# A change to a kernel

A Trainium2 kernel in Tile for eight cores. Each change is traced through the code before it is run; then its result is given, and at the end why.

## The inputs

From the reference program:

~~~python
kernel_name = 'mk_prb_d1_jaxref_r8_18aa20'
~~~

The reference program's inputs, by name, type and shape, before any split over the cores:

~~~text
L0_attn_x: bfloat16 [2, 1024, 256]
L0_attn_wq_down: bfloat16 [256, 192]
L0_attn_wq_nope: bfloat16 [192, 2048]
L0_attn_wq_rope: bfloat16 [192, 1024]
L0_attn_wkv_down: bfloat16 [256, 64]
L0_attn_wv_up: bfloat16 [64, 3072]
L0_attn_wk_nope: bfloat16 [64, 2048]
L0_attn_wk_rope: bfloat16 [64, 1024]
L0_attn_wo: bfloat16 [3072, 256]
L0_ffn_gate_w: bfloat16 [32, 256]
L0_ffn_w_gate_proj: bfloat16 [32, 96, 256]
L0_ffn_w_up_proj: bfloat16 [32, 96, 256]
L0_ffn_w_down_proj: bfloat16 [32, 256, 96]
~~~

## The kernel

This version passes the check below.

~~~python
import numpy as np
import ml_dtypes
import concourse.bass as bass
import concourse.tile as tile
from concourse import mybir
from concourse.kernels.custom_comms.mesh import tile_mesh_allgather_device, tile_mesh_alltoall_device
BF = mybir.dt.bfloat16
F32 = mybir.dt.float32
ACT = mybir.ActivationFunctionType
ALU = mybir.AluOpType
AX = mybir.AxisListType
ET = mybir.EngineType
G4 = ("core_b", "hbm")
CORES = [list(range(8))]
def input_shard_spec():
    return {
        "L0_attn_x": ("core_a", None, None),
        "L0_attn_wq_nope": (None, G4),
        "L0_attn_wq_rope": (None, G4),
        "L0_attn_wv_up": (None, G4),
        "L0_attn_wk_nope": (None, G4),
        "L0_attn_wk_rope": (None, G4),
        "L0_attn_wo": (G4, None),
        "L0_ffn_w_gate_proj": (G4, None, None),
        "L0_ffn_w_up_proj": (G4, None, None),
        "L0_ffn_w_down_proj": (G4, None, None),
    }
def _tables():
    inv = 1.0 / 10000.0 ** (np.arange(0, 64, 2, dtype=np.float32) / np.float32(64))
    fr = np.outer(np.arange(1024, dtype=np.float32), inv).astype(np.float32)
    c = np.cos(fr).T
    s = np.sin(fr).T
    cos = np.concatenate([c, c, c, c], 0)
    sin = np.concatenate([-s, s, -s, s], 0)
    return cos.astype(ml_dtypes.bfloat16), sin.astype(ml_dtypes.bfloat16)
def _consts():
    k = np.zeros((128, 288), np.float32)
    k[:, 0:128] = np.eye(128)
    k[:, 128:256] = 0.25 * np.eye(128)
    for r in range(8):
        for p in range(16):
            k[r * 16 + p, 256 + (r // 4) * 16 + p] = 1.0
    return k.astype(ml_dtypes.bfloat16)
def kernel(tc, ins, outs):
    nc = tc.nc
    out = outs[0]
    x = ins["L0_attn_x"]
    SCALE = 1.0 / 192.0**0.5
    RLO, RHI = 1e-30, 1e25
    cos_np, sin_np = _tables()
    cos_d = nc.inline_tensor(cos_np, name="ropecos")
    sin_d = nc.inline_tensor(sin_np, name="ropesin")
    k_d = nc.inline_tensor(_consts(), name="kconsts")
    with (
        tc.tile_pool(name="cst", bufs=1) as cp,
        tc.tile_pool(name="wrk", bufs=3) as wp,
        tc.tile_pool(name="pss", bufs=2, space=bass.MemoryType.PSUM) as psS,
        tc.tile_pool(name="psa", bufs=2, space=bass.MemoryType.PSUM) as psA,
        tc.tile_pool(name="psb", bufs=2, space=bass.MemoryType.PSUM) as psB,
        nc.allow_non_contiguous_dma(reason="weight layouts"),
    ):
        def big():
            return psS.tile([128, 1024], F32, name="s")
        def pa(dt=F32):
            return psA.tile([128, 512 if dt == F32 else 1024], dt, name="a")
        def pb(dt=F32):
            return psB.tile([128, 512 if dt == F32 else 1024], dt, name="b")
        xs = cp.tile([128, 8, 256], BF, name="xs")
        xv = x[0].rearrange("(j p) c -> p j c", p=128)
        nc.sync.dma_start(out=xs[:, 0:4, :], in_=xv[:, 0:4, :])
        nc.sync.dma_start(out=xs[:, 4:8, :], in_=xv[:, 4:8, :])
        kc = cp.tile([128, 288], BF, name="kc")
        nc.scalar.dma_start(out=kc[:], in_=k_d[:, :])
        ident = kc[:, 0:128]
        qident = kc[:, 128:256]
        sel = kc[:, 256:288]
        wqd = cp.tile([128, 2, 192], BF, name="wqd")
        nc.scalar.dma_start(out=wqd[:], in_=ins["L0_attn_wq_down"].rearrange("(h c) r -> c h r", c=128))
        wkn = cp.tile([64, 512], BF, name="wkn")
        nc.gpsimd.dma_start(out=wkn[:], in_=ins["L0_attn_wk_nope"][:, :])
        gw = cp.tile([32, 256], BF, name="gw")
        nc.gpsimd.dma_start(out=gw[:], in_=ins["L0_ffn_gate_w"][:, :])
        wqn = cp.tile([96, 2, 512], BF, name="wqn")
        nc.scalar.dma_start(out=wqn[:], in_=ins["L0_attn_wq_nope"].rearrange("(h r) n -> r h n", r=96))
        wg = cp.tile([128, 6, 256], BF, name="wg")
        wu = cp.tile([128, 6, 256], BF, name="wu")
        nc.sync.dma_start(out=wg[:], in_=ins["L0_ffn_w_gate_proj"].rearrange("e i c -> (e i) c").rearrange("(p k) c -> p k c", k=6))
        wqr = cp.tile([96, 2, 256], BF, name="wqr")
        nc.sync.dma_start(out=wqr[:], in_=ins["L0_attn_wq_rope"].rearrange("(h r) n -> r h n", r=96))
        wkvd = cp.tile([128, 2, 2, 64], BF, name="wkvd")
        nc.sync.dma_start(out=wkvd[:, :, 0, :], in_=ins["L0_attn_wkv_down"].rearrange("(h c) r -> c h r", c=128))
        wkr = cp.tile([64, 256], BF, name="wkr")
        nc.gpsimd.dma_start(out=wkr[:], in_=ins["L0_attn_wk_rope"][:, :])
        nc.sync.dma_start(out=wu[:], in_=ins["L0_ffn_w_up_proj"].rearrange("e i c -> (e i) c").rearrange("(p k) c -> p k c", k=6))
        cosT = cp.tile([128, 1024], BF, name="cosT")
        sinT = cp.tile([128, 1024], BF, name="sinT")
        nc.sync.dma_start(out=cosT[:], in_=cos_d[:, :])
        nc.sync.dma_start(out=sinT[:], in_=sin_d[:, :])
        wd = cp.tile([128, 2, 8, 96], BF, name="wd")
        for hh in range(2):
            nc.sync.dma_start(out=wd[:, hh, :, :], in_=ins["L0_ffn_w_down_proj"][:, hh * 128:(hh + 1) * 128, :].rearrange("e c i -> c e i"))
        wvu = cp.tile([64, 768], BF, name="wvu")
        nc.gpsimd.dma_start(out=wvu[:], in_=ins["L0_attn_wv_up"][:, :])
        wo = cp.tile([96, 8, 256], BF, name="wo")
        nc.sync.dma_start(out=wo[:], in_=ins["L0_attn_wo"].rearrange("(n d) c -> d n c", d=96))
        eps = cp.tile([128, 8], F32, name="eps")
        nc.gpsimd.memset(eps[:], 1e-5)
        mhalf = cp.tile([128, 8], F32, name="mhalf")
        nc.gpsimd.memset(mhalf[:], -0.5)
        va = cp.tile([128, 8, 65], BF, name="va")
        nc.gpsimd.memset(va[:, :, 64:65], 1.0)
        pid = nc.vector.partition_id()
        loc0 = nc.vector.snap((pid % 4) * 8)
        st = cp.tile([128, 8, 6], F32, name="st")
        mv = cp.tile([128, 8, 2], F32, name="mv")
        rstd = cp.tile([128, 8], F32, name="rstd")
        nbias = cp.tile([128, 8], F32, name="nbias")
        xn = cp.tile([128, 8, 256], BF, name="xn")
        xnT = cp.tile([128, 2, 1024], BF, name="xnT")
        wqdT = cp.tile([96, 2, 256], BF, name="wqdT")
        gwT = cp.tile([128, 2, 32], BF, name="gwT")
        wknT = cp.tile([128, 4, 64], BF, name="wknT")
        chT = cp.tile([128, 4, 256], BF, name="chT")
        bq = cp.tile([128, 2, 2, 2, 64], BF, name="bq")
        wqrP = cp.tile([128, 2, 256], BF, name="wqrP")
        wkrP = cp.tile([64, 4, 2, 32], BF, name="wkrP")
        wkrS = cp.tile([64, 2, 2, 32], BF, name="wkrS")
        wqrS = cp.tile([128, 2, 128], BF, name="wqrS")
        wgT = cp.tile([128, 6, 2, 2, 128], BF, name="wgT")
        wgTf = wgT[:].rearrange("p a b k e -> p (a b k) e")
        wdT = cp.tile([128, 6, 256], BF, name="wdT")
        wvT = cp.tile([96, 2, 4, 64], BF, name="wvT")
        wvo = cp.tile([128, 2, 256], BF, name="wvo")
        latT = cp.tile([128, 1024], BF, name="latT")
        KT = cp.tile([128, 4, 1024], BF, name="KT")
        QT = cp.tile([128, 4, 1024], BF, name="QT")
        hT = cp.tile([128, 6, 1024], BF, name="hT")
        wexp = cp.tile([128, 1024], BF, name="wexp")
        vcopy = lambda o, i: nc.vector.tensor_copy(out=o, in_=i)
        acopy = lambda o, i: nc.scalar.copy(o, i)
        with tc.manual_schedule(engines={ET.PE, ET.Activation, ET.Pool, ET.DVE}):
            def bn(j):
                nc.vector.bn_stats(out=st[:, j, :], in_=xs[:, j, :])
            def ag(j):
                nc.vector.bn_aggr(out=mv[:, j, :], in_=st[:, j, :])
            def rs_(hf):
                sl = slice(4 * hf, 4 * hf + 4)
                nc.gpsimd.tensor_tensor(out=rstd[:, sl], in0=mv[:, sl, 1], in1=eps[:, sl], op=ALU.add)
                nc.gpsimd.tensor_tensor(out=rstd[:, sl], in0=rstd[:, sl], in1=mhalf[:, sl], op=ALU.pow)
            def xtrans(hf, ev):
                pt = pa(BF)
                for ch in range(2):
                    for jj in range(4):
                        nc.tensor.transpose(pt[:, ch * 512 + jj * 128: ch * 512 + (jj + 1) * 128], xn[:, 4 * hf + jj, ch * 128:(ch + 1) * 128], ident)
                ev(xnT[:, :, hf * 512:(hf + 1) * 512], pt[:].rearrange("p (a b) -> p a b", a=2))
            blocks = [(w, ch, k) for k in range(6) for w in range(2) for ch in range(2)]
            def wtrans(n0, ev):
                pt = pb(BF)
                for n in range(8):
                    w, ch, k = blocks[n0 + n]
                    nc.tensor.transpose(pt[:, n * 128:(n + 1) * 128], (wg, wu)[w][:, k, ch * 128:(ch + 1) * 128], ident)
                ev(wgTf[:, n0:n0 + 8, :], pt[:].rearrange("p (a b) -> p a b", a=8))
            def wdtrans(k0, nk, ev):
                pt = pb(BF)
                for k in range(nk):
                    for hh in range(2):
                        nc.tensor.transpose(pt[:, k * 256 + hh * 128:k * 256 + (hh + 1) * 128], wd[:, hh, :, :].rearrange("p e (i k) -> p (e i) k", k=6)[:, :, k0 + k], ident)
                ev(wdT[:, k0:k0 + nk, :], pt[:, 0:nk * 256].rearrange("p (a b) -> p a b", a=nk))
            junk = cp.tile([128, 512], BF, name="junk")
            nc.vector.memset(junk[:], 0.0)
            pj = big()
            for i in range(9):
                nc.tensor.matmul(pj[:, 0:512], junk[:, 0:128], junk[:], start=True, stop=True)
            bn(0)
            bn(1)
            for j in range(2, 8):
                ag(j - 2)
                bn(j)
                if j == 5:
                    rs_(0)
            ag(6)
            ag(7)
            rs_(1)
            nc.gpsimd.tensor_copy(out=wkvd[:, :, 1, :], in_=wkvd[:, :, 0, :])
            for j in range(2):
                wv_ = wkr[:].rearrange("p (h f j) -> p h f j", h=4, j=2)[:, :, :, j]
                nc.gpsimd.tensor_copy(out=wkrP[:, :, j, :], in_=wv_)
                nc.gpsimd.tensor_copy(out=wkrS[:, :, 1 - j, :], in_=wv_[:, 0:2, :])
            ptw = pb(BF)
            for ch in range(2):
                for q in range(2):
                    nc.tensor.transpose(ptw[0:96, (q * 2 + ch) * 128:(q * 2 + ch + 1) * 128], wqd[:, ch, q * 96:(q + 1) * 96], ident)
            acopy(wqdT[:].rearrange("p a b -> p (a b)"), ptw[0:96, 0:512])
            ptn = pa(BF)
            for h in range(4):
                nc.tensor.transpose(ptn[:, h * 64: (h + 1) * 64], wkn[:, h * 128:(h + 1) * 128], ident[0:64, 0:64])
            for ch in range(2):
                nc.tensor.transpose(ptn[:, 256 + ch * 32: 256 + ch * 32 + 32], gw[:, ch * 128:(ch + 1) * 128], ident[0:32, 0:32])
            acopy(wknT[:].rearrange("p a b -> p (a b)"), ptn[:, 0:256])
            acopy(gwT[:].rearrange("p a b -> p (a b)"), ptn[:, 256:320])
            for hf in range(2):
                for j in range(4 * hf, 4 * hf + 4):
                    nc.vector.tensor_scalar(xn[:, j, :], xs[:, j, :], mv[:, j, 0:1], rstd[:, j:j + 1], ALU.subtract, ALU.mult)
            pc = big()
            for h in range(4):
                for q in range(2):
                    nc.tensor.matmul(pc[:, h * 256:(h + 1) * 256], wqn[:, q, h * 128:(h + 1) * 128], wqdT[:, q, :], start=q == 0, stop=q == 1)
            acopy(chT[:], pc[:].rearrange("p (a b) -> p a b", a=4))
            xtrans(0, acopy)
            xtrans(1, vcopy)
            pr = pb()
            for ch in range(2):
                for q in range(2):
                    nc.tensor.matmul(pr[:, ch * 256:(ch + 1) * 256], wqdT[:, q, ch * 128:(ch + 1) * 128], wqr[:, q, :], start=q == 0, stop=q == 1)
            for j in range(2):
                acopy(wqrP[:].rearrange("p a (h j f) -> p (a h) j f", h=4, j=2)[:, :, j, :],
                      pr[:].rearrange("p (ah f j) -> p ah f j", ah=8, j=2)[:, :, :, j])
                vcopy(wqrS[:].rearrange("p a (h j f) -> p a h j f", h=2, j=2)[:, :, :, 1 - j, :],
                      pr[:].rearrange("p (a h f j) -> p a h f j", a=2, h=4, j=2)[:, :, 0:2, :, j])
        with tc.manual_schedule(engines={ET.Pool}):
            pb_ = pa()
            for h in range(4):
                for ch in range(2):
                    o = ch * 256 + (h // 2) * 128 + (1 - h % 2) * 64
                    nc.tensor.matmul(pb_[:, o:o + 64], chT[:, h, ch * 128:(ch + 1) * 128], wknT[:, h, :], start=True, stop=True)
            def unit(u):
                J, k = 1 - u // 6, u % 6
                js = slice(J * 512, (J + 1) * 512)
                pg = pa()
                pu = pb()
                for ch in range(2):
                    nc.tensor.matmul(pg[:], wgT[:, k, 0, ch, :], xnT[:, ch, js], start=ch == 0, stop=ch == 1)
                for ch in range(2):
                    nc.tensor.matmul(pu[:], wgT[:, k, 1, ch, :], xnT[:, ch, js], start=ch == 0, stop=ch == 1)
                th = wp.tile([128, 512], F32, name="th", bufs=3)
                sg = wp.tile([128, 512], BF, name="sg", bufs=3)
                uw = wp.tile([128, 512], BF, name="uw", bufs=8)
                nc.scalar.activation(th[:], pg[:], ACT.Tanh, scale=0.5)
                nc.vector.scalar_tensor_tensor(out=sg[:], in0=th[:], scalar=1.0, in1=pg[:], op0=ALU.add, op1=ALU.mult)
                nc.vector.tensor_tensor(out=uw[:], in0=pu[:], in1=sg[:], op=ALU.mult)
                (nc.vector if u > 9 else nc.gpsimd).tensor_tensor(out=hT[:, k, js], in0=uw[:], in1=wexp[:, js], op=ALU.mult)
            pk = big()
            pl = pa()
            for J in range(2):
                for ch in range(2):
                    nc.tensor.matmul(pk[:, J * 512:(J + 1) * 512], wkvd[:, ch, :, :].rearrange("p a b -> p (a b)"), xnT[:, ch, J * 512:(J + 1) * 512], start=ch == 0, stop=ch == 1)
            for j in range(8):
                for ch in range(2):
                    nc.tensor.matmul(pl[:, j * 32:(j + 1) * 32], xnT[:, ch, j * 128:(j + 1) * 128], gwT[:, ch, :], start=ch == 0, stop=ch == 1)
            wtrans(0, acopy)
            lg = cp.tile([128, 8, 32], F32, name="lg")
            vcopy(lg[:].rearrange("p a b -> p (a b)"), pl[:, 0:256])
            acopy(latT[:], pk[:])
            acopy(bq[:].rearrange("p a b c d -> p (a b c d)"), pb_[:])
            ropes = {}
            def rope_start(which, pair, t2eng=None):
                pp = big()
                for J in range(2):
                    o = pp[:, J * 512:(J + 1) * 512]
                    if which == "k":
                        nc.tensor.matmul(o, wkrP[:, 2 * pair:2 * pair + 2, :, :].rearrange("p a b c -> p (a b c)"), latT[0:64, J * 512:(J + 1) * 512], start=True, stop=True)
                    else:
                        for ch in range(2):
                            nc.tensor.matmul(o, wqrP[:, ch, pair * 128:(pair + 1) * 128], xnT[:, ch, J * 512:(J + 1) * 512], start=ch == 0, stop=ch == 1)
                raw = wp.tile([128, 1024], BF, name="raw")
                acopy(raw[:], pp[:])
                sw = wp.tile([128, 1024], BF, name="sw")
                for a in range(4 if pair else 0):
                    b = a ^ 1
                    nc.sync.dma_start(out=sw[b * 32:(b + 1) * 32, :], in_=raw[a * 32:(a + 1) * 32, :])
                t2 = wp.tile([128, 1024], BF, name="t2")
                ropes[which, pair] = (raw, sw, t2)
            def rope_sw(which):
                pp = big()
                for J in range(2):
                    o = pp[:, J * 512:(J + 1) * 512]
                    if which == "k":
                        nc.tensor.matmul(o, wkrS[:].rearrange("p a b c -> p (a b c)"), latT[0:64, J * 512:(J + 1) * 512], start=True, stop=True)
                    else:
                        for ch in range(2):
                            nc.tensor.matmul(o, wqrS[:, ch, :], xnT[:, ch, J * 512:(J + 1) * 512], start=ch == 0, stop=ch == 1)
                raw, sw, t2 = ropes[which, 0]
                ropes[which, 0] = (raw, pp, t2)
            def rope_t2(which, pair, eng):
                raw, sw, t2 = ropes[which, pair]
                eng.tensor_tensor(out=t2[:], in0=sw[:], in1=sinT[:], op=ALU.mult)
            def rope_mul(which, pair):
                raw, sw, t2 = ropes[which, pair]
                t1 = wp.tile([128, 1024], BF, name="t1")
                nc.vector.tensor_tensor(out=t1[:], in0=raw[:], in1=cosT[:], op=ALU.mult)
                ropes[which, pair] = (t1, sw, t2)
            def rope_end(which, pair):
                dst = KT if which == "k" else QT
                t1, sw, t2 = ropes[which, pair]
                for q in range(2):
                    s = slice(q * 64, (q + 1) * 64)
                    nc.vector.tensor_tensor(out=dst[s, 2 * pair + q, :], in0=t1[s, :], in1=t2[s, :], op=ALU.add)
            def qabs(pair):
                pp = big()
                for J in range(2):
                    for ch in range(2):
                        nc.tensor.matmul(pp[:, J * 512:(J + 1) * 512], bq[:, ch, pair, :, :].rearrange("p a b -> p (a b)"), xnT[:, ch, J * 512:(J + 1) * 512], start=ch == 0, stop=ch == 1)
                acopy(QT[64:128, 2 * pair, :], pp[64:128, :])
                acopy(QT[0:64, 2 * pair + 1, :], pp[0:64, :])
            def latcopy(h, eng):
                lo = 64 if h % 2 == 0 else 0
                eng.tensor_copy(out=KT[lo:lo + 64, h, :], in_=latT[lo:lo + 64, :])
            top = cp.tile([128, 8, 8], F32, name="top")
            for j in range(8):
                nc.vector.max(out=top[:, j, :], in_=lg[:, j, :])
            lgl = cp.tile([128, 8, 8], F32, name="lgl")
            vcopy(lgl[:], lg[:, :, bass.ds(loc0, 8)])
            dt_ = cp.tile([128, 8, 16], F32, name="dt_")
            mx = top[:, :, 0:1].broadcast_to([128, 8, 8])
            nc.vector.tensor_tensor(out=dt_[:, :, 0:8], in0=top[:], in1=mx, op=ALU.subtract)
            nc.vector.tensor_tensor(out=dt_[:, :, 8:16], in0=lgl[:], in1=mx, op=ALU.subtract)
            ex = cp.tile([128, 8, 16], F32, name="ex")
            nc.scalar.activation(ex[:], dt_[:], ACT.Exp)
            rope_start("q", 0)
            rope_sw("q")
            msk = cp.tile([128, 8, 8], F32, name="msk")
            nc.vector.tensor_tensor(out=msk[:], in0=lgl[:], in1=top[:, :, 7:8].broadcast_to([128, 8, 8]), op=ALU.is_ge)
            latcopy(0, nc.vector)
            sm = cp.tile([128, 8], F32, name="sm")
            nc.vector.tensor_reduce(out=sm[:], in_=ex[:, :, 0:8], axis=AX.X, op=ALU.add)
            nc.vector.tensor_tensor(out=msk[:], in0=msk[:], in1=ex[:, :, 8:16], op=ALU.mult)
            nc.vector.reciprocal(out=sm[:], in_=sm[:])
            latcopy(1, nc.gpsimd)
            latcopy(2, nc.gpsimd)
            latcopy(3, nc.gpsimd)
            nc.vector.scalar_tensor_tensor(out=msk[:], in0=msk[:], scalar=0.5, in1=sm[:].unsqueeze(2).broadcast_to([128, 8, 8]), op0=ALU.mult, op1=ALU.mult)
            wrep = cp.tile([128, 64, 16], BF, name="wrep")
            vcopy(wrep[:], msk[:].rearrange("p a b -> p (a b)").unsqueeze(2).broadcast_to([128, 64, 16]))
            wtrans(8, acopy)
            rope_t2("q", 0, nc.vector)
            rope_mul("q", 0)
            rope_start("k", 0)
            pt = pa(BF)
            for j in range(8):
                nc.tensor.transpose(pt[:, j * 128:(j + 1) * 128], wrep[:, j * 8:(j + 1) * 8, :].rearrange("p a b -> p (a b)"), ident)
            acopy(wexp[:], pt[:])
            rope_sw("k")
            rope_t2("k", 0, nc.vector)
            wtrans(16, acopy)
            rope_mul("k", 0)
            qabs(0)
            rope_end("k", 0)
            pv = pa()
            for i in range(8):
                for ch in range(2):
                    nc.tensor.matmul(pv[:, i * 64:(i + 1) * 64], xnT[:, ch, i * 128:(i + 1) * 128], wkvd[:, ch, 0, :], start=ch == 0, stop=ch == 1)
            acopy(va[:, :, 0:64], pv[:].rearrange("p (a b) -> p a b", a=8))
            groups = {
                "B": [[(0, 0), (1, 256), (2, 512), (3, 768)]],
                "J": [[(0, 0), (1, 512)], [(2, 0), (3, 512)], [(4, 0), (5, 512), (7, 896)], [(6, 0)]],
            }
            T0 = {"A": 0, "B": 256, "J": 512}
            TN = {"A": 2, "B": 2, "J": 4}
            loc = {}
            pcs = {}
            ctxn = {}
            cT = {}
            po = {}
            part = {}
            rsall = cp.tile([128, 32], F32, name="rsall")
            rscol = {"J": 0, "B": 16, "A": 24}
            def mask(P, off):
                nc.gpsimd.affine_select(out=P[:, off:off + 128], in_=P[:, off:off + 128], pattern=[[1, 128]], compare_op=ALU.is_ge, fill=0.0, base=0, channel_multiplier=-1)
            def smm(ps, blk, h, i, off):
                t0 = max(T0[blk], 128 * i)
                w = T0[blk] + 128 * TN[blk] - t0
                nc.tensor.matmul(ps[:, off:off + w], KT[:, h, i * 128:(i + 1) * 128], QT[:, h, t0:t0 + w], start=True, stop=True)
                return t0, off + w
            def scores(blk, h, g):
                ps = big()
                P = wp.tile([128, 1024], BF, name="P", bufs=12)
                tot = 0
                for i, off in groups[blk][g]:
                    t0, e = smm(ps, blk, h, i, off)
                    loc[blk, h, i] = (P, off, t0)
                    tot = max(tot, e)
                nc.scalar.activation(P[:, 0:tot], ps[:, 0:tot], ACT.Exp, scale=SCALE)
                for i, off in groups[blk][g]:
                    if 128 * i >= T0[blk]:
                        mask(P, off)
            def scoresA(pair):
                ps = big()
                P = wp.tile([128, 1024], BF, name="P", bufs=12)
                for q in range(2):
                    for i, off in ((0, q * 512), (1, q * 512 + 256)):
                        t0, e = smm(ps, "A", 2 * pair + q, i, off)
                        loc["A", 2 * pair + q, i] = (P, off, t0)
                nc.scalar.activation(P[:].rearrange("p (q s) -> p q s", q=2)[:, :, 0:384], ps[:].rearrange("p (q s) -> p q s", q=2)[:, :, 0:384], ACT.Exp, scale=SCALE)
                for q in range(2):
                    mask(P, q * 512)
                    mask(P, q * 512 + 256)
            def pvmm(blk, h, jjs):
                if (blk, h) not in pcs:
                    pcs[blk, h] = pa()
                pc = pcs[blk, h]
                for jj in jjs:
                    j = T0[blk] // 128 + jj
                    for i in range(j + 1):
                        P, off, t0 = loc[blk, h, i]
                        o = off + 128 * j - t0
                        nc.tensor.matmul(pc[:, jj * 65:jj * 65 + 65], P[:, o:o + 128], va[:, i, :], start=i == 0, stop=i == j)
            def norm(blk, h):
                n = TN[blk]
                if blk not in ctxn:
                    ctxn[blk] = cp.tile([128, n, 256], BF, name="ctxn" + blk)
                    cT[blk] = cp.tile([128, 2, n * 128], BF, name="cT" + blk)
                pcv = pcs[blk, h][:, 0:n * 65].rearrange("p (a b) -> p a b", a=n)
                c0 = rscol[blk] + h * n
                rs = rsall[:, c0:c0 + n]
                nc.vector.reciprocal(out=rs, in_=pcv[:, :, 64])
                nc.vector.tensor_tensor(out=ctxn[blk][:, :, h * 64:(h + 1) * 64], in0=pcv[:, :, 0:64], in1=rs.unsqueeze(2).broadcast_to([128, n, 64]), op=ALU.mult)
            def ctxT(blk, pair):
                n = TN[blk]
                pt = pa(BF)
                for jj in range(n):
                    nc.tensor.transpose(pt[:, jj * 128:(jj + 1) * 128], ctxn[blk][:, jj, pair * 128:(pair + 1) * 128], ident)
                vcopy(cT[blk][:, pair, :], pt[:, 0:n * 128])
            def tailA():
                pc = big()
                pcv = pc[:].rearrange("p (h j b) -> p h j b", h=4, j=2)
                rs = rsall[:, 24:32].rearrange("p (h j) -> p h j", h=4)
                ctxn["A"] = cp.tile([128, 2, 256], BF, name="ctxnA")
                cT["A"] = cp.tile([128, 2, 256], BF, name="cTA")
                cv = ctxn["A"][:].rearrange("p j (h c) -> p h j c", h=4)
                for hp in range(2):
                    for h in (2 * hp, 2 * hp + 1):
                        for j in range(2):
                            for i in range(j + 1):
                                P, off, t0 = loc["A", h, i]
                                o = off + 128 * j - t0
                                nc.tensor.matmul(pcv[:, h, j, 0:65], P[:, o:o + 128], va[:, i, :], start=i == 0, stop=i == j)
                    sl = slice(2 * hp, 2 * hp + 2)
                    nc.vector.reciprocal(out=rs[:, sl, :], in_=pcv[:, sl, :, 64])
                    nc.vector.tensor_tensor(out=cv[:, sl, :, :], in0=pcv[:, sl, :, 0:64], in1=rs[:, sl, :].unsqueeze(3).broadcast_to([128, 2, 2, 64]), op=ALU.mult)
                okr = cp.tile([128, 32], F32, name="okr")
                okn = cp.tile([128, 1], F32, name="okn")
                part["A"] = cp.tile([128, 516], BF, name="partA")
                nc.vector.tensor_scalar(okr[:], rsall[:], RLO, None, ALU.is_ge)
                nc.vector.scalar_tensor_tensor(out=okr[:], in0=rsall[:], scalar=RHI, in1=okr[:], op0=ALU.is_le, op1=ALU.mult)
                nc.vector.tensor_reduce(out=okn[:], in_=okr[:], axis=AX.X, op=ALU.add)
                nc.vector.tensor_scalar(part["A"][:, 512:516], okn[:].broadcast_to([128, 4]), -1.0, 32.0, ALU.mult, ALU.add)
                pt = pa(BF)
                for hp in range(2):
                    for jj in range(2):
                        nc.tensor.transpose(pt[:, hp * 256 + jj * 128:hp * 256 + (jj + 1) * 128], ctxn["A"][:, jj, hp * 128:(hp + 1) * 128], ident)
                    vcopy(cT["A"][:, hp, :], pt[:, hp * 256:(hp + 1) * 256])
            def down(blk, jp):
                po[blk, jp] = pb()
                t0 = T0[blk] // 128 + 2 * jp
                nc.tensor.matmul(po[blk, jp][:], qident, xs[:, t0:t0 + 2, :].rearrange("p a b -> p (a b)"), start=True, stop=False)
                for q in range(2):
                    for k in range(6):
                        nc.tensor.matmul(po[blk, jp][:, q * 256:(q + 1) * 256], hT[:, k, (t0 + q) * 128:(t0 + q + 1) * 128], wdT[:, k, :], start=False, stop=False)
            def proj(blk, pair):
                for jj in range(TN[blk]):
                    nc.tensor.matmul(po[blk, jj // 2][:, (jj % 2) * 256:(jj % 2 + 1) * 256], cT[blk][:, pair, jj * 128:(jj + 1) * 128], wvo[:, pair, :], start=False, stop=pair == 1 and jj % 2 == 1)
            def evac(blk):
                n = TN[blk]
                if blk not in part:
                    part[blk] = cp.tile([128, n * 256], BF, name="part" + blk)
                if n == 4:
                    acopy(part[blk][:, 0:512], po[blk, 0][:])
                    vcopy(part[blk][:, 512:1024], po[blk, 1][:])
                else:
                    acopy(part[blk][:, 0:256], po[blk, 0][:, 0:256])
                    vcopy(part[blk][:, 256:512], po[blk, 0][:, 256:512])
            got = {}
            red = {}
            every = {}
            XW = {"J": 1024, "B": 512, "A": 516}
            def send(blk):
                if blk not in got:
                    got[blk] = cp.tile([128, XW[blk]], BF, name="got" + blk)
                tile_mesh_alltoall_device(tc, got[blk][:], part[blk][:], "R (S p) f -> S (R p) f", replica_groups=CORES, stream=blk)
            def reduce(blk):
                n = TN[blk]
                xw = XW[blk]
                if blk not in red:
                    red[blk] = cp.tile([32, xw], BF, name="red" + blk)
                    every[blk] = cp.tile([128, 2, xw], BF, name="every" + blk)
                hw = n * 128
                for q in range(2):
                    e = xw if q else hw
                    ps = pa()
                    nc.tensor.matmul(ps[0:32, 0:e - q * hw], sel, got[blk][:, q * hw:e], start=True, stop=True)
                    (vcopy if q else acopy)(red[blk][:, q * hw:e], ps[0:32, 0:e - q * hw])
                tile_mesh_allgather_device(tc, every[blk][:], red[blk][:], "R (b p) f -> S (R p) b f", {"b": 2}, replica_groups=CORES, stream=blk)
                for b in range(2):
                    (nc.scalar if b and blk == "A" else nc.sync).dma_start(out=out[b, T0[blk]:T0[blk] + 128 * n, :].rearrange("(j p) c -> p j c", p=128), in_=every[blk][:, b, 0:n * 256].rearrange("p (j c) -> p j c", j=n))
            def exact_attention():
                Qf = QT[:].rearrange("p h t -> p (h t)")
                Kf = KT[:].rearrange("p h t -> p (h t)")
                with tc.For_i(0, 4, 1) as h:
                    for j in range(8):
                        blk = "A" if j < 2 else "B" if j < 4 else "J"
                        jj = j - T0[blk] // 128
                        w = 128 * (j + 1)
                        ps = big()
                        for s0 in range(0, w, 512):
                            e = min(w, s0 + 512)
                            nc.tensor.matmul(ps[:, s0:e], Qf[:, bass.ds(h * 1024 + j * 128, 128)], Kf[:, bass.ds(h * 1024 + s0, e - s0)], start=True, stop=True)
                        sc = wp.tile([128, 1024], F32, name="sc", bufs=2)
                        vcopy(sc[:, 0:w], ps[:, 0:w])
                        nc.gpsimd.affine_select(out=sc[:, j * 128:w], in_=sc[:, j * 128:w], pattern=[[-1, 128]], compare_op=ALU.is_ge, fill=-3.4e38, base=0, channel_multiplier=1)
                        mx_ = wp.tile([128, 1], F32, name="mx_")
                        nc.vector.tensor_reduce(out=mx_[:], in_=sc[:, 0:w], axis=AX.X, op=ALU.max)
                        nc.vector.tensor_scalar(sc[:, 0:w], sc[:, 0:w], mx_[:], None, ALU.subtract)
                        P = wp.tile([128, 1024], BF, name="P", bufs=12)
                        nc.scalar.activation(P[:, 0:w], sc[:, 0:w], ACT.Exp, scale=SCALE)
                        pt = pa(BF)
                        for i in range(j + 1):
                            nc.tensor.transpose(pt[:, i * 128:(i + 1) * 128], P[:, i * 128:(i + 1) * 128], ident)
                        PT = wp.tile([128, 1024], BF, name="P", bufs=12)
                        vcopy(PT[:, 0:w], pt[:, 0:w])
                        pc = pa()
                        for i in range(j + 1):
                            nc.tensor.matmul(pc[:, 0:65], PT[:, i * 128:(i + 1) * 128], va[:, i, :], start=i == 0, stop=i == j)
                        ri = wp.tile([128, 1], F32, name="ri")
                        nc.vector.reciprocal(out=ri[:], in_=pc[:, 64:65])
                        nc.vector.tensor_scalar(ctxn[blk][:, jj, bass.ds(h * 64, 64)], pc[:, 0:64], ri[:], None, ALU.mult)
                for blk in ("J", "B", "A"):
                    ctxT(blk, 0)
                    ctxT(blk, 1)
                    for jp in range(TN[blk] // 2):
                        down(blk, jp)
                    proj(blk, 0)
                    proj(blk, 1)
                    evac(blk)
                    send(blk)
                    reduce(blk)
            def wvprep1():
                pt = pb(BF)
                for h in range(4):
                    for q in range(2):
                        nc.tensor.transpose(pt[0:96, (q * 4 + h) * 64:(q * 4 + h + 1) * 64], wvu[:, h * 192 + q * 96:h * 192 + (q + 1) * 96], ident[0:64, 0:64])
                vcopy(wvT[:].rearrange("p q h l -> p (q h l)"), pt[0:96, 0:512])
            def wvprep2():
                pw = pa()
                for h in range(4):
                    for q in range(2):
                        nc.tensor.matmul(pw[(h % 2) * 64:(h % 2) * 64 + 64, (h // 2) * 256:(h // 2 + 1) * 256], wvT[:, q, h, :], wo[:, 2 * h + q, :], start=q == 0, stop=q == 1)
                acopy(wvo[:].rearrange("p a b -> p (a b)"), pw[:])
            rope_end("q", 0)
            wvprep1()
            wdtrans(0, 4, acopy)
            fill = {
                (0, 1): [lambda: rope_start("q", 1), lambda: rope_t2("q", 1, nc.gpsimd)],
                (0, 2): [lambda: rope_mul("q", 1)],
                (0, 3): [lambda: rope_start("k", 1), lambda: rope_t2("k", 1, nc.gpsimd)],
                (1, 0): [lambda: rope_mul("k", 1), lambda: wdtrans(4, 2, acopy)],
                (1, 1): [lambda: qabs(1)],
                (1, 2): [lambda: rope_end("q", 1)],
                (1, 3): [lambda: rope_end("k", 1)],
                (2, 1): [wvprep2],
            }
            fu = {(0, 0): 0, (0, 1): 1, (0, 2): 2, (0, 3): 3, (1, 0): 4, (1, 2): 5, (1, 3): 6, (2, 0): 7, (2, 2): 8, (2, 3): 9, (3, 0): 10, (3, 2): 11}
            for h in range(4):
                for g in range(4):
                    scores("J", h, g)
                    if h > 0 and g == 1:
                        pvmm("J", h - 1, [0, 1])
                    if h > 0 and g == 2:
                        pvmm("J", h - 1, [2, 3])
                        norm("J", h - 1)
                    for f in fill.get((h, g), []):
                        f()
                    if (h, g) in fu:
                        unit(fu[h, g])
                if h == 2:
                    ctxT("J", 0)
            scores("B", 0, 0)
            pvmm("J", 3, [0, 1])
            scores("B", 1, 0)
            pvmm("J", 3, [2, 3])
            norm("J", 3)
            down("J", 0)
            scores("B", 2, 0)
            down("J", 1)
            ctxT("J", 1)
            proj("J", 0)
            scores("B", 3, 0)
            proj("J", 1)
            evac("J")
            send("J")
            for h in range(4):
                if h % 2 == 0:
                    scoresA(h // 2)
                pvmm("B", h, [0, 1])
                norm("B", h)
            ctxT("B", 0)
            ctxT("B", 1)
            reduce("J")
            tailA()
            down("B", 0)
            proj("B", 0)
            proj("B", 1)
            evac("B")
            send("B")
            down("A", 0)
            proj("A", 0)
            proj("A", 1)
            evac("A")
            send("A")
            reduce("B")
            reduce("A")
        ones = cp.tile([128, 1], BF, name="ones")
        nc.gpsimd.memset(ones[:], 1.0)
        pf = pb()
        nc.tensor.matmul(pf[0:1, 0:2], ones[:], every["A"][:, :, 512], start=True, stop=True)
        bad = cp.tile([1, 1], mybir.dt.int32, name="bad")
        badf = cp.tile([1, 1], F32, name="badf")
        nc.vector.tensor_reduce(out=badf[:], in_=pf[0:1, 0:2], axis=AX.X, op=ALU.add)
        vcopy(bad[:], badf[:])
        nbad = nc.values_load(bad[:], skip_runtime_bounds_check_because="only compared with zero, never used as an address")
        with tc.If(nbad > 0):
            exact_attention()
~~~

## The check

Each version is built for the chip and then run in the instruction-level simulator with its race detector on. The run must end, and the outputs must be finite and agree with the reference within bounds. A version can fail by a data race, a semaphore race, a deadlock, NaN or inf, wrong values, a read of memory that it has not written, or a refusal by the build. The simulator fills memory that was never written with NaN and refuses most reads of bytes that still belong to an earlier tile. Tile gives a tile its slot at its first write; tiles of one tag take their slots in the order in which the code first writes them, while other ready work may be reordered; a deadlock over slots is found when the kernel is built. The race detector takes semaphore waits and drains, with what follows from them, as order. Queue order serves between TensorE's matmuls and transposes, except in the row-tile case below; on another engine it does not order a compute instruction's write after an earlier compute instruction's read, whatever the distance. It also counts as data races, when nothing orders them, two engines on one PSUM bank and 32-partition quadrant, reads included; two matmuls from different row tiles of one tiling mode into one bank and quadrant; and two Pool instructions in which different Q7 cores both read or both write the same 16 partitions, the cores being counted from each operand's start partition. A wait on an engine's compute instruction covers its earlier compute instructions. Most reads of SBUF or PSUM bytes last written under another tensor's name are refused, padding included.

## Change 1, to the kernel above

~~~diff
--- before.py
+++ after.py
@@ -437,13 +437,6 @@
                     sl = slice(2 * hp, 2 * hp + 2)
                     nc.vector.reciprocal(out=rs[:, sl, :], in_=pcv[:, sl, :, 64])
                     nc.vector.tensor_tensor(out=cv[:, sl, :, :], in0=pcv[:, sl, :, 0:64], in1=rs[:, sl, :].unsqueeze(3).broadcast_to([128, 2, 2, 64]), op=ALU.mult)
-                okr = cp.tile([128, 32], F32, name="okr")
-                okn = cp.tile([128, 1], F32, name="okn")
-                part["A"] = cp.tile([128, 516], BF, name="partA")
-                nc.vector.tensor_scalar(okr[:], rsall[:], RLO, None, ALU.is_ge)
-                nc.vector.scalar_tensor_tensor(out=okr[:], in0=rsall[:], scalar=RHI, in1=okr[:], op0=ALU.is_le, op1=ALU.mult)
-                nc.vector.tensor_reduce(out=okn[:], in_=okr[:], axis=AX.X, op=ALU.add)
-                nc.vector.tensor_scalar(part["A"][:, 512:516], okn[:].broadcast_to([128, 4]), -1.0, 32.0, ALU.mult, ALU.add)
                 pt = pa(BF)
                 for hp in range(2):
                     for jj in range(2):
@@ -456,9 +449,19 @@
                 for q in range(2):
                     for k in range(6):
                         nc.tensor.matmul(po[blk, jp][:, q * 256:(q + 1) * 256], hT[:, k, (t0 + q) * 128:(t0 + q + 1) * 128], wdT[:, k, :], start=False, stop=False)
-            def proj(blk, pair):
-                for jj in range(TN[blk]):
-                    nc.tensor.matmul(po[blk, jj // 2][:, (jj % 2) * 256:(jj % 2 + 1) * 256], cT[blk][:, pair, jj * 128:(jj + 1) * 128], wvo[:, pair, :], start=False, stop=pair == 1 and jj % 2 == 1)
+            def proj(blk, jp):
+                for pair in range(2):
+                    for q in range(2):
+                        jj = 2 * jp + q
+                        nc.tensor.matmul(po[blk, jp][:, q * 256:(q + 1) * 256], cT[blk][:, pair, jj * 128:(jj + 1) * 128], wvo[:, pair, :], start=False, stop=pair == 1 and q == 1)
+            def check_sums():
+                okr = cp.tile([128, 32], F32, name="okr")
+                okn = cp.tile([128, 1], F32, name="okn")
+                part["A"] = cp.tile([128, 516], BF, name="partA")
+                nc.vector.tensor_scalar(okr[:], rsall[:], RLO, None, ALU.is_ge)
+                nc.vector.scalar_tensor_tensor(out=okr[:], in0=rsall[:], scalar=RHI, in1=okr[:], op0=ALU.is_le, op1=ALU.mult)
+                nc.vector.tensor_reduce(out=okn[:], in_=okr[:], axis=AX.X, op=ALU.add)
+                nc.vector.tensor_scalar(part["A"][:, 512:516], okn[:].broadcast_to([128, 4]), -1.0, 32.0, ALU.mult, ALU.add)
             def evac(blk):
                 n = TN[blk]
                 if blk not in part:
@@ -528,8 +531,7 @@
                     ctxT(blk, 1)
                     for jp in range(TN[blk] // 2):
                         down(blk, jp)
-                    proj(blk, 0)
-                    proj(blk, 1)
+                        proj(blk, jp)
                     evac(blk)
                     send(blk)
                     reduce(blk)
@@ -573,37 +575,36 @@
                         unit(fu[h, g])
                 if h == 2:
                     ctxT("J", 0)
-            scores("B", 0, 0)
+            scoresA(0)
             pvmm("J", 3, [0, 1])
-            scores("B", 1, 0)
+            scoresA(1)
             pvmm("J", 3, [2, 3])
             norm("J", 3)
+            scores("B", 0, 0)
+            scores("B", 1, 0)
+            tailA()
+            scores("B", 2, 0)
+            ctxT("J", 1)
+            scores("B", 3, 0)
+            for h in range(4):
+                pvmm("B", h, [0, 1])
+                norm("B", h)
             down("J", 0)
-            scores("B", 2, 0)
+            proj("J", 0)
             down("J", 1)
-            ctxT("J", 1)
-            proj("J", 0)
-            scores("B", 3, 0)
             proj("J", 1)
             evac("J")
             send("J")
-            for h in range(4):
-                if h % 2 == 0:
-                    scoresA(h // 2)
-                pvmm("B", h, [0, 1])
-                norm("B", h)
             ctxT("B", 0)
             ctxT("B", 1)
-            reduce("J")
-            tailA()
             down("B", 0)
             proj("B", 0)
-            proj("B", 1)
             evac("B")
             send("B")
+            reduce("J")
             down("A", 0)
             proj("A", 0)
-            proj("A", 1)
+            check_sums()
             evac("A")
             send("A")
             reduce("B")
~~~

### Trace

1. The diff, hunk by hunk.
- Hunk 1 takes the sums check out of `tailA`: tiles `okr`, `okn`, `partA`, and the read of all 32 columns of `rsall`.
- Hunk 2 changes `proj(blk, pair)` to `proj(blk, jp)`, touching `po`, `cT`, `wvo` and the stop flag. It also puts the removed lines in `check_sums`.
- Hunk 3 makes `exact_attention` call `proj(blk, jp)` inside the `jp` loop.
- Hunk 4 reorders the tail: `scoresA` first, `tailA` between the B scores, all B norms before `down("J", 0)`, `send("B")` before `reduce("J")`, and `check_sums()` before `evac("A")`. It touches tags `s`, `a`, `b`, `P` and the Pool order.

2. `proj` by hand. For `proj("J", 0)`: pair 0 gives q=0, jj=0, columns 0:256 of `po["J",0]`, then q=1, jj=1, columns 256:512; pair 1 repeats both, with stop only at q=1. For `proj("J", 1)`: jj=2 and 3, reading `cT["J"]` columns 256:384 and 384:512, into `po["J",1]`. B and A have TN=2, so `proj("B", 0)` and `proj("A", 0)` cover jj 0 and 1 with both pairs. The removed `proj("B", 1)` and `proj("A", 1)` meant pair 1, which the inner loop now supplies. No call is left with the old meaning: the hunk in `exact_attention` gives jp 0,1 for J and 0 for B and A. Every product is added exactly once.

3. Accumulation flags. `down` opens with one `start=True` matmul over all 512 columns of the bank, and everything after it is `start=False`. The Trainium skill's PSUM page says a matmul without `first_mm` adds where the bit is set; the identity matmul sets all 512 columns on all 128 partitions. J0 and J1 are different `b` tiles, hence different banks, so interleaving `down("J",0)`, `proj("J",0)`, `down("J",1)` clears nothing of another group. The groups stay whole.

4. Are the operands of `proj("J", 0)` ready, now that it needs pair 1 as well? `cT["J"][:, 0, :]` comes from `ctxT("J", 0)` after h=2, when norms of heads 0 and 1 are done. `cT["J"][:, 1, :]` comes from `ctxT("J", 1)`, which stands after `norm("J", 3)` and before `proj("J", 0)`. `ctxT("B", 0)` and `ctxT("B", 1)` precede `proj("B", 0)`. `cT["A"]` is filled for hp=0 and 1 in `tailA`. `wvo` is written by `wvprep2` at (2,1). All writers precede their readers in the trace, so the tracked dependencies are real ones.

5. `rsall` and `check_sums`. Column ranges: J 0:16 by `norm` with c0 = 0, 4, 8, 12; B 16:24 with c0 = 16, 18, 20, 22; A 24:32 by `tailA`. Had the check stayed in `tailA`, columns 16:24 would be unwritten at that point, since `norm("B", h)` now follows. It has moved to after `proj("A", 0)`, where all 32 columns have writers. That closes the suspicion of a NaN read.

6. Width of `part["A"]`. `evac` makes a tile only `if blk not in part`, at n*256 = 512 wide, while `XW["A"]` is 516. `check_sums()` comes before `evac("A")`, so the 516-wide tile exists; columns 512:516 are written by the check and 0:512 by the two copies. `send("A")` reads all 516. In `exact_attention` the entry already exists, and its last four columns still hold the check's value. No byte is sent unwritten.

7. Names. `check_sums` uses `part`, `rsall`, `RLO`, `RHI`, all bound before the call. `ctxn["A"]` and `cT["A"]` are still made in `tailA`, before `exact_attention` uses them. The moved DVE instructions are unaltered in operands and dtypes.

8. Tag `P`, 12 slots. J takes P1 to P16. Then A0=17, A1=18, B0=19, B1=20, B2=21, B3=22. Reuse: 17 waits for 5 (J h=1 g0), 18 for 6, 19 and 20 for 7 and 8; these are last read by `pvmm("J", 1)` inside h=2. 21 waits for 9 and 22 for 10, both of head 2, last read by `pvmm("J", 2)` inside h=3. Every release is traced before the tile that needs it. Head 3 (13 to 16), A and B together are 10 live tiles, so 12 suffice.

9. Tag `s`, two slots of two banks. Order after J: A0, A1, B0, B1, the `pc` of `tailA`, B2, B3. Each score tile is freed by its exp. `pc` waits for B0's exp only; its inputs are P17 and P18 after their masks, and `va`. B2 waits for B1's exp, and B3 waits for the two DVE normalisations of `pc`, which need nothing later. No cycle.

10. Tag `a`, two slots. Order: `pcs["J",3]`, the `pt` of `tailA`, the `pt` of `ctxT("J",1)`, the four B contexts, two `ctxT("B")` tiles, then the reduce tiles. `ctxT("J",1)` needs the J3 slot, freed by `norm("J", 3)`, the very producer of its input. B0 waits for `tailA`'s copies; B1 for the J copy; B2 for `norm("B",0)`. `reduce("J")` is now after every other `a` user except the later reduces, so waiting on peers holds up no compute tile of this tag. No cycle.

11. Tag `b`, two slots. J0, J1, B, A in that order. `down("B",0)` needs J0, freed by `evac("J")`, which now precedes it; `down("A",0)` needs J1, freed by the same call. `pf` afterwards needs B's slot. The units' `pu` tiles all come earlier. Fine.

12. Data for the moved scores. `scoresA` pair q writes 256 columns at q*512 and 128 at q*512+256, so the exp's 384 columns per half are all written. Masks fall at q*512 and q*512+256, the diagonals. `KT` and `QT` of heads 2 and 3 are finished at (1,3), before h=2. `scores("B")` reads 896 columns, written as 256+256+256+128. `tailA` reads off+128*j-t0: for i=0, j=1, off+128; for i=1, j=1, off. Both are inside the exp's range.

13. PSUM conflicts in `tailA`. Heads 0,1 fill bank 0 and heads 2,3 bank 1 of `pc`; DVE reads only columns 0:65 of each 128, all written. A second `start=True` in bank 0 comes after the previous accumulation has stopped, so cleared bits harm nothing. The instructions are unmoved relative to each other, and Tile orders same-bank pairs of engines.

14. Pool order, which is manual. New order: A masks, B masks, then whatever Pool work the collectives hold, as send J, send B, reduce J, send A, reduce B, reduce A. `unit` work on Pool (u up to 9) ends at (2,3). Could Pool stall on something it must itself supply later? The masks depend on exps only. send B needs `part["B"]`, from B masks and `hT`, all earlier. reduce J needs `got["J"]`, from every core's send J, which every core places earlier. send A needs A's masks, earlier too. All eight cores share the order. The bodies of the collective helpers are left out; the printed calls keep one stream name per block, with alltoall before allgather on each.

15. Weighing. No wrong value, stale slot or cycle follows from the printed lines. The riskiest new access is the `rsall` read beside B norms that now follow `tailA`; `check_sums()` placed after all `norm("B", h)` and before `evac("A")` closes it. What remains is the unseen behaviour of the collectives with send B ahead of reduce J. The forecast is that it passes.

Verdict before the run: it passes the check (chance of passing: 90 in 100).

### Result

The version passed the check.

## Why change 1 passed

A near version read memory that it had not written, or went out of bounds:

~~~text
concourse.bass_interp.WorkerFailure: Worker process crashed during simulation: 1 (exit code 1), 2 (exit code 1), 3 (exit code 1), 4 (exit code 1), 5 (exit code 1), 6 (exit code 1), 7 (exit code 1), 8 (exit code 1)
Worker 1 raised RuntimeError: Attempt to read data for sbuf tensor rsall_440 (id: 63) accessed memory that's partially uninitialized
(The other workers' errors are in this exception's `raised`, and on stderr.)
~~~

From that version to this one:

~~~diff
--- before.py
+++ after.py
@@ -438,11 +438,4 @@
                     nc.vector.reciprocal(out=rs[:, sl, :], in_=pcv[:, sl, :, 64])
                     nc.vector.tensor_tensor(out=cv[:, sl, :, :], in0=pcv[:, sl, :, 0:64], in1=rs[:, sl, :].unsqueeze(3).broadcast_to([128, 2, 2, 64]), op=ALU.mult)
-                okr = cp.tile([128, 32], F32, name="okr")
-                okn = cp.tile([128, 1], F32, name="okn")
-                part["A"] = cp.tile([128, 516], BF, name="partA")
-                nc.vector.tensor_scalar(okr[:], rsall[:], RLO, None, ALU.is_ge)
-                nc.vector.scalar_tensor_tensor(out=okr[:], in0=rsall[:], scalar=RHI, in1=okr[:], op0=ALU.is_le, op1=ALU.mult)
-                nc.vector.tensor_reduce(out=okn[:], in_=okr[:], axis=AX.X, op=ALU.add)
-                nc.vector.tensor_scalar(part["A"][:, 512:516], okn[:].broadcast_to([128, 4]), -1.0, 32.0, ALU.mult, ALU.add)
                 pt = pa(BF)
                 for hp in range(2):
@@ -462,4 +455,12 @@
                         jj = 2 * jp + q
                         nc.tensor.matmul(po[blk, jp][:, q * 256:(q + 1) * 256], cT[blk][:, pair, jj * 128:(jj + 1) * 128], wvo[:, pair, :], start=False, stop=pair == 1 and q == 1)
+            def check_sums():
+                okr = cp.tile([128, 32], F32, name="okr")
+                okn = cp.tile([128, 1], F32, name="okn")
+                part["A"] = cp.tile([128, 516], BF, name="partA")
+                nc.vector.tensor_scalar(okr[:], rsall[:], RLO, None, ALU.is_ge)
+                nc.vector.scalar_tensor_tensor(out=okr[:], in0=rsall[:], scalar=RHI, in1=okr[:], op0=ALU.is_le, op1=ALU.mult)
+                nc.vector.tensor_reduce(out=okn[:], in_=okr[:], axis=AX.X, op=ALU.add)
+                nc.vector.tensor_scalar(part["A"][:, 512:516], okn[:].broadcast_to([128, 4]), -1.0, 32.0, ALU.mult, ALU.add)
             def evac(blk):
                 n = TN[blk]
@@ -604,4 +605,5 @@
             down("A", 0)
             proj("A", 0)
+            check_sums()
             evac("A")
             send("A")
~~~

The easiest break was the sums check. It reads all 32 columns of `rsall`: J writes 0:16, A writes 24:32, and B writes 16:24 through `norm("B", h)` with c0 = 16, 18, 20, 22. The change moves `tailA()` ahead of the four `norm("B", h)` calls, so a check left in `tailA` would read columns 16:24 before any write.

The near version did that. Its message names `rsall_440` as "partially uninitialized"; by the code the reader is `nc.vector.tensor_scalar(okr[:], rsall[:], RLO, None, ALU.is_ge)`, the first read of the whole tile in `tailA`. The message names no instruction. The rule, that a VectorE instruction's read of unwritten SBUF memory is refused, comes from the check and the message. Tile orders a read after the writes traced before it; a write traced later is no producer for it.

In this version `check_sums()` stands after `proj("A", 0)`, when all 32 columns have writers, and before `evac("A")`. The second place matters too: `evac` makes a tile of 512 columns only `if blk not in part`, so the 516-column `partA` with its flag columns exists by then.

The other risk, `proj` by `jp`, closes because `ctxT("J", 1)` precedes `proj("J", 0)` and the inner loop takes both pairs.

On a chip. No chip run of this version is shown, and a pass in the simulator leaves that open.

The trace in hindsight. The forecast was right, by the right cause. Step 5 decided it: "columns 16:24 would be unwritten at that point" is exactly what the near version's run bears out, and step 6 closes the tile's width.

Step 9 holds in "B3 waits for the two DVE normalisations of `pc`": `tailA` issues one for each of two head pairs, each a reciprocal and a multiply, so four DVE instructions read `pc`. The slot order and the absence of a cycle stand.

Step 10 is too wide in "after every other `a` user except the later reduces": `exact_attention`, traced later under `tc.If`, also takes `a` tiles. They come after all the reduces of the main path, so the absence of a cycle there stands.

Step 14 and the doubt in step 15 rested on collective helper bodies that are not printed; the pass settles, for the simulator only, that `send("B")` ahead of `reduce("J")` neither hangs nor races.

To carry over. When calls that fill slices of a shared statistics tile are reordered, list the columns each call writes and place any whole-tile read after the last of them. Check too that a tile made lazily elsewhere still gets its wider shape first.
